# A change to a kernel

A Trainium2 kernel in raw Bass. Each change is traced through the code before it is run; then its result is given, and at the end why.

## The inputs

From the reference program:

~~~python
kernel_name = 'mk_conv_attn_hybrid_d2_conv_nchw256_r2_dcbaa4'
~~~

The reference program's inputs, by name, type and shape:

~~~text
x: float32 [4, 128, 32, 32]
L0_conv_Wq: float32 [16, 128]
L0_conv_bq: float32 [16]
L0_conv_Wk: float32 [16, 128]
L0_conv_bk: float32 [16]
L0_conv_Wv: float32 [128, 128]
L0_conv_bv: float32 [128]
L0_conv_gamma: float32 [1]
L1_attn_qkv_w: float32 [128, 2048]
L1_attn_qkv_b: float32 [2048]
L1_attn_lunchbox: float32 [128, 32]
L1_attn_proj_w: float32 [1024, 128]
L1_attn_proj_b: float32 [128]
L1_ffn_router_w: float32 [8, 128]
L1_ffn_w1: float32 [8, 341, 128]
L1_ffn_w2: float32 [8, 128, 341]
L1_ffn_w3: float32 [8, 341, 128]
~~~

## The kernel

This version passes the check below. Parts that the changes do not touch are left out, as marked.

~~~python
from contextlib import ExitStack
import concourse.bass as bass
from concourse import mybir
ALU = mybir.AluOpType
ACT = mybir.ActivationFunctionType
AX_X = mybir.AxisListType.X
F32 = mybir.dt.float32
F32R = mybir.dt.float32r
BF16 = mybir.dt.bfloat16
I32 = mybir.dt.int32
P = 128
C_IDENT = 0
# ... lines 13 to 16 left out
FFN_MAX = 72
# ... lines 18 to 22 left out
class Uses:
    def __init__(self, filled, drained, order):
        self.filled, self.drained = filled, drained
        self.at = {use: n for n, use in enumerate(order)}
        assert len(self.at) == len(order)
    def before(self, i, use, n=0):
        return self.at[use, i, n] + 1
    def after(self, i, use, n=0):
# ... lines 31 to 33 left out
def conv_attn_moe_kernel(nc, x, cst, tri, tokid, pad_ids, wqk, bqk, wvT, bvB, gammaB, wq, bq, lunch, wvD, bvD, wp, bpB,
                         routerT, w13, w2T, out):
    IMAGES, C, N = x.shape
    TILES = N // P
    TOKENS = IMAGES * N
    DQK = 16
    STACK = 4 * DQK
    HEADS = wp.shape[1]
    EXPERTS = routerT.shape[1]
    HID2 = w13.shape[2]
    HID = HID2 // 2
    CHUNK = -(-HID // 3)
    REGION = TOKENS + P
    EARLY_TILES = -(-(2 * (IMAGES - 1) * N - EXPERTS * (P - 1)) // P)
    FFN_TILES = 2 * TOKENS // P + EXPERTS - 1
    LATE_TILES = FFN_TILES - EARLY_TILES
# ... lines 50 to 52 left out
    HALVES = 2 * IMAGES
    SLOTS8 = 8
    EARLY_WORDS, LATE_WORDS = -(-EARLY_TILES // SLOTS8), -(-LATE_TILES // SLOTS8)
    H13 = 170
    W_A = HID2 // 2 + 1
    HALF = N // 2
# ... lines 59 to 62 left out
    y_dram = nc.dram_tensor("y_dram", [RESULTS, C], F32, kind="Internal").ap()
    with ExitStack() as ctx:
# ... lines 65 to 68 left out
        def sem(name):
            return ctx.enter_context(nc.semaphore(name))
# ... lines 71 to 80 left out
        wv_hi = sb("wv_hi", [P, HEADS * C], F32R)
# ... lines 82 to 95 left out
        qk_hi = sb("qk_hi", [P, N], F32R)
# ... lines 97 to 100 left out
        xt = sb("xt", [P, TILES, C])
# ... lines 102 to 113 left out
        ln1 = sb("ln1", [P, TILES, C])
        lnT = sb("lnT", [P, N])
        lnT_hi = sb("lnT_hi", [P, N], F32R)
        lnT_lo = sb("lnT_lo", [P, N], F32R)
# ... lines 118 to 129 left out
        t2 = sb("t2", [P, IMAGES * TILES, C])
        wp_raw = t2[:, (IMAGES - 1) * TILES:IMAGES * TILES, :]
# ... lines 132 to 149 left out
        gates = sb("gates", [P, 2, IMAGES * TILES])
        base = sb("base", [P, EXPERTS])
        tok = sb("tok", [P, 2 * TILES], I32)
        slots = sb("slots", [P, IMAGES, 2 * TILES], I32)
        counts = sb("counts", [1, EXPERTS])
        counts_i = sb("counts_i", [1, EXPERTS], I32)
        n_tiles, left = sb("n_tiles", [1, EXPERTS]), sb("left", [1, EXPERTS])
        some_ends, more_ends, ends = (sb(name, [1, EXPERTS]) for name in ("some_ends", "more_ends", "ends"))
        taken = sb("taken", [1, EXPERTS])
        offset, jump = sb("offset", [1, EXPERTS + 1]), sb("jump", [1, EXPERTS])
        past = sb("past", [1, EARLY_WORDS * SLOTS8, EXPERTS])
        expert_f, row_f = sb("expert_f", [1, EARLY_WORDS * SLOTS8]), sb("row_f", [1, EARLY_WORDS * SLOTS8])
        word_f = sb("word_f", [1, EARLY_WORDS])
# ... lines 163 to 168 stand in the diff
            assert used[0] <= TILES * N
            return spare[:, used[0] - cols:used[0]]
        w13_hi = place(W13).bitcast(F32R)
        x_rows = [place(XW) for _ in range(SLOTS8)]
        y_rows = [place(C) for _ in range(SLOTS8)]
# ... lines 174 to 186 stand in the diff
        def order_a(h):
            def next_image(i):
                return [("qk", i, 0), ("xt", i, 0), ("v", i, 0)] + [("scores", i, n) for n in range(TILES)] + [("rows", i, 0)]
            order, last = next_image(0), IMAGES - 1
            for i in range(IMAGES):
                if i > 0:
                    order += [("turned", i - 1, 1)] * (h == 1) + [("ln2", i - 1, h)] + [("route", i - 1, 0)] * (h == 0)
                if i < last:
                    order += next_image(i + 1)
# ... lines 196 to 199 left out
        def order_s(b):
            order = [("scores", 0, m) for m in range(K)]
            for i in range(IMAGES):
                order += [("rank", i - 1, 0)] * (i > 0 and b == 0) + [("vh", i, k) for k in range(HEADS // 2)]
                if i + 1 < IMAGES:
                    order += [("scores", i + 1, m) for m in range(K)]
            return order
        def order_c(b):
            return [use for i in range(IMAGES) for use in [("pv", i, k) for k in range(K)]
                    + [("ln1", i, 0), ("qsum" if b == 0 else "bias", i, 0), ("attn", i, 0)]]
        A = [Uses(sem(f"a_filled{h}"), sem(f"a_drained{h}"), order_a(h)) for h in range(2)]
        S = [Uses(sem(f"s_filled{b}"), sem(f"s_drained{b}"), order_s(b)) for b in range(2)]
        Cb = [Uses(sem(f"c_filled{b}"), sem(f"c_drained{b}"), order_c(b)) for b in range(2)]
        def routing(i, h):
            return (A[0], bank_a[0]) if i == IMAGES - 1 else (A[h], bank_a[h])
        def ranking(i):
            return (A[0], bank_a[0]) if i == IMAGES - 1 else (S[0], bank_s[0])
        stack_step, max_step = sem("stack_step"), sem("max_step")
        norm_step, gate_step = sem("norm_step"), sem("gate_step")
        rstd_ready, exp_ready = sem("rstd_ready"), sem("exp_ready")
        ids_added, ln2_copied = sem("ids_added"), sem("ln2_copied")
        xs_stored = [sem(f"xs_stored{i}") for i in range(IMAGES)]
        pads_made, surplus_stored, pads_placed, pads_stored = sem("pads_made"), sem("surplus_stored"), sem("pads_placed"), sem("pads_stored")
        STACK_STEPS, MAX_STEPS, NORM_STEPS, GATE_STEPS = 2, 4, 16, 23
        LN1_STEP, SECOND_STEP, BOTH_STEP, SLOT_STEP = 8, 6, 11, 15
        LN2_STEP = (12, 16)
        setup, den_ready, tok_step = sem("setup"), sem("den_ready"), sem("tok_step")
        heads_made, vh_high, lnT_high, lnT_low = sem("heads_made"), sem("vh_high"), sem("lnT_high"), sem("lnT_low")
        wv_turned, wv_high, g_step, bias_ready = sem("wv_turned"), sem("wv_high"), sem("g_step"), sem("bias_ready")
        G_STEPS = 3
        tables_ready, table_step, hidden_cleared = sem("tables_ready"), sem("table_step"), sem("hidden_cleared")
        w13_low = sem("w13_low")
        gathered = [sem(f"gathered{k}") for k in range(SLOTS8)]
# ... lines 233 to 239 stand in the diff
        out_kept, out_stored = sem("out_kept"), sem("out_stored")
        def at_least(eng, s, value):
            if not isinstance(value, int) or value > 0:
                eng.wait_ge(s, value)
        def gathered_value(t, k):
            return t // SLOTS8 * 16 + 16
        scattered_value = gathered_value
        ident = cst_s[:, C_IDENT:C_IDENT + P]
        block = ctx.enter_context(nc.Block())
        @block.sync
        def _(sp):
            sp.dma_start(xc[:], x[0]).then_inc(x_loaded, 16)
            sp.dma_start(wqk_s[:], wqk).then_inc(loaded["wqk"], 16)
            sp.dma_start(vec_s[:, 0:1], bqk).then_inc(loaded["wqk"], 16)
            sp.dma_start(vec_s[:, 1:2], gammaB).then_inc(loaded["wqk"], 16)
            sp.dma_start(cst_s[:], cst).then_inc(loaded["cst"], 16)
            sp.dma_start(tri_s[:], tri).then_inc(loaded["cst"], 16)
            sp.dma_start(wvT_s[:], wvT).then_inc(loaded["wv"], 16)
            sp.dma_start(bvB_s[:], bvB).then_inc(loaded["wv"], 16)
            for dst, src in ((wq_s, wq), (bq_s, bq), (lunch_s, lunch), (wvD_s, wvD), (bvD_s, bvD), (wp_raw, wp), (bpB_s, bpB)):
                sp.dma_start(dst if dst is wp_raw else dst[:], src).then_inc(loaded["attn"], 16)
            sp.dma_start(routerT_s[:], routerT).then_inc(loaded["router"], 16)
            sp.dma_start(tok[:], tokid).then_inc(loaded["tok"], 16)
            def load_x(i):
                sp.wait_ge(A[1].filled, A[1].full(i - 1, "v"))
                sp.dma_start(xc[:], x[bass.ds(i, 1)].rearrange("i c n -> c (i n)")).then_inc(x_loaded, 16)
            load_x(1)
            sp.wait_ge(pads_made, 1)
            sp.dma_start(xs_dram[SURPLUS:SURPLUS + EXPERTS * P, :].rearrange("(e p) c -> p e c", p=P), pads[:]).then_inc(surplus_stored, 16)
            sp.dma_start(w13_raw, w13.rearrange("p e h -> p (e h)")).then_inc(w13_loaded, 16)
            for i in range(2, IMAGES):
# ... lines 271 to 282 stand in the diff
                    sp.wait_ge(scattered[k], scattered_value(t - SLOTS8, k))
                sp.dma_start(x_rows[k], xs_dram[bass.ds(row, P), :]).then_inc(gathered[k], 16)
            for c in Cb:
                sp.wait_ge(c.filled, c.full(last, "pv", K - 1))
            for half, (first, tiles) in enumerate(((0, EARLY_TILES), (EARLY_TILES, LATE_TILES))):
                sp.wait_ge(tables_ready, half + 1)
                if half == 0:
                    sp.wait_ge(surplus_stored, 16)
                    for i in range(last):
                        sp.wait_ge(xs_stored[i], 2 * TILES * 16)
                else:
                    sp.wait_ge(xs_stored[last], 2 * TILES * 16)
                    sp.wait_ge(pads_stored, EXPERTS * 16)
                for j in range(0, tiles, 4):
                    some = min(4, tiles - j)
                    rows = nc.values_load_multi_w_load_instructions(tables[half][1][0:1, j:j + some], engines=[mybir.EngineType.SP],
                                                                    min_val=0, max_val=SURPLUS + (EXPERTS - 1) * P)[1]
                    for n in range(some):
                        load_rows(first + j + n, rows[n])
            for k in range(SLOTS8):
                sp.wait_ge(scattered[k], scattered_value((FFN_TILES - 1 - k) // SLOTS8 * SLOTS8 + k, k))
            for h in range(HALVES):
                for k in range(2):
                    rows = y_dram[k * TOKENS + h * HALF:k * TOKENS + (h + 1) * HALF, :]
                    sp.dma_start(y_in[:, h, k], rows.rearrange("(n p) c -> p n c", p=P)).then_inc(y_loaded[h], 16)
            for h in range(HALVES):
                sp.wait_ge(out_kept, h + 1)
                sp.dma_start(out[h // 2, :, h % 2 * HALF:(h % 2 + 1) * HALF], y_out[h]).then_inc(out_stored, 16)
            sp.wait_ge(out_stored, 16 * HALVES)
        @block.tensor
        def _(pe):
            def mm(bank, lhsT, rhs, start=True, stop=True):
                return nc.tensor.matmul(bank, lhsT, rhs, start=start, stop=stop)
            def project_qk(i):
                pe.wait_ge(x_loaded, i * 16 + 16)
                for h in range(2):
                    pe.wait_ge(A[h].drained, A[h].before(i, "qk"))
                    mm(bank_a[h][:, :], wqk_s[:], xc[:, h * HALF:(h + 1) * HALF]).then_inc(A[h].filled, 1)
            def project_xt(i):
                for h in range(2):
                    pe.wait_ge(A[h].drained, A[h].before(i, "xt"))
# ... lines 324 to 327 left out
            def project_v(i):
                for h in range(2):
                    pe.wait_ge(A[h].drained, A[h].before(i, "v"))
                    for j in range(4):
                        n = 4 * h + j
                        last = mm(bank_a[h][:, j * C:(j + 1) * C], xc[:, n * P:(n + 1) * P], wvT_s[:])
                    last.then_inc(A[h].filled, 1)
            def scores_by_query(i, n):
                if n == 0:
                    pe.wait_ge(stack_step, i * STACK_STEPS + (STACK_STEPS + 1))
                for h in range(2):
                    pe.wait_ge(A[h].drained, A[h].before(i, "scores", n))
                    mm(bank_a[h][:, :], q_stack[0:STACK, n * P:(n + 1) * P],
                       k_stack[0:STACK, h * HALF:(h + 1) * HALF]).then_inc(A[h].filled, 1)
            def max_rows(i):
                pe.wait_ge(max_step, i * MAX_STEPS + MAX_STEPS)
                for h in range(2):
                    pe.wait_ge(A[h].drained, A[h].before(i, "rows"))
# ... lines 346 to 348 left out
            def scores_by_key(i, m):
                if m == 0:
                    for h in range(2):
                        pe.wait_ge(A[h].drained, A[h].after(i, "rows"))
                s = S[m % 2]
                pe.wait_ge(s.drained, s.before(i, "scores", m // 2))
                for h in range(2):
                    last = mm(bank_s[m % 2][:, h * HALF:(h + 1) * HALF], k_stack[:, m * P:(m + 1) * P],
                              q_stack[:, h * HALF:(h + 1) * HALF])
                last.then_inc(s.filled, 1)
            def weigh_values(i, n):
# ... lines 360 to 364 left out
                for m in range(TILES):
                    last = mm(bank_c[n % 2][:, 0:VCOLS], probs[:, m, n * P:(n + 1) * P], v_ext[:, m, :],
# ... lines 367 to 372 left out
            def turn_ln1(i, h):
                pe.wait_ge(norm_step, i * NORM_STEPS + LN1_STEP // 2 * (h + 1))
                pe.wait_ge(Cb[h].drained, Cb[h].before(i, "ln1"))
                turn_half(bank_c[h], ln1, h).then_inc(Cb[h].filled, 1)
            def turn_wv():
                pe.wait_ge(loaded["attn"], 16 * 7)
                for h in range(2):
                    for j in range(4):
                        last = nc.tensor.transpose(bank_c[h][:, j * C:(j + 1) * C], wvD_s[:, 4 * h + j, :], ident)
                    last.then_inc(wv_turned, 1)
                nc.tensor.transpose(bank_s[0][:, 0:P], bpB_s[:], ident).then_inc(wv_turned, 1)
            def head_sums(i):
                for h in range(2):
                    pe.wait_ge(Cb[h].drained, Cb[h].after(i, "ln1"))
                for hd in range(HEADS):
                    last = mm(bank_c[0][:, 2 * hd:2 * hd + 2], wq_s[:, hd * P:(hd + 1) * P], ln1_sum[:, :])
                last.then_inc(Cb[0].filled, 1)
            def head_values(i, hd):
                s = S[hd % 2]
                pe.wait_ge(s.drained, s.before(i, "vh", hd // 2))
                if hd == 0:
                    pe.wait_ge(lnT_high, 2 * i + 2)
                for n, (w, t) in enumerate(((wv_hi, lnT_hi), (wv_lo, lnT_hi), (wv_hi, lnT_lo))):
                    if hd == 0 and n == 2:
                        pe.wait_ge(lnT_low, 2 * i + 2)
                    for h in range(2):
                        last = mm(bank_s[hd % 2][:, h * HALF:(h + 1) * HALF], w[:, hd * C:(hd + 1) * C], t[:, h * HALF:(h + 1) * HALF],
                                  start=(n == 0), stop=(n == 2))
                last.then_inc(s.filled, 1)
            def biases(i):
                pe.wait_ge(g_step, i * G_STEPS + G_STEPS)
                pe.wait_ge(Cb[1].drained, Cb[1].before(i, "bias"))
                mm(bank_c[1][:, 0:HEADS], wp_sum[:], g_bv[:]).then_inc(Cb[1].filled, 1)
            def project_heads(i, pair, ks):
                h, r = pair // 2, pair % 2
                if ks.start == 0:
                    for s in S:
                        pe.wait_ge(s.drained, s.after(i, "vh", pair))
                    if r == 0:
                        pe.wait_ge(Cb[h].drained, Cb[h].before(i, "attn"))
                dst = bank_c[h][:, r * 2 * P:(r + 1) * 2 * P]
                for k in ks:
                    for n, (w, v) in enumerate(((wp_hi, vh_hi), (wp_lo, vh_hi), (wp_hi, vh_lo))):
                        last = mm(dst, w[:, k, :], v[:, 2 * r:2 * r + 2, k * P:(k + 1) * P],
# ... lines 417 to 419 left out
            def turn_out(i, h):
                uses, bank = routing(i, h)
                pe.wait_ge(Cb[h].drained, Cb[h].after(i, "attn"))
# ... lines 423 to 432 left out
            def route(i, h):
# ... lines 434 to 437 left out
                for n in range(4 * h, 4 * h + 4):
                    last = mm(bank_a[0][:, n * EXPERTS:(n + 1) * EXPERTS], lnT[:, n * P:(n + 1) * P], routerT_s[:])
                if h == 1:
                    last.then_inc(A[0].filled, 1)
            def rank(i):
# ... lines 443 to 447 left out
                mm(bank[:, 0:W], tri_s[:, 0:P], flat, stop=False)
                for n in range(1, TILES):
                    mm(bank[:, n * EXPERTS:W], tri_s[:, P:2 * P], flat[:, 0:W - n * EXPERTS], start=False, stop=False)
                for n in range(TILES):
                    last = mm(bank[:, W:W + EXPERTS], tri_s[:, P:2 * P], both[:, n, :], start=False, stop=(n == TILES - 1))
# ... lines 453 to 506 left out
            pe.wait_ge(loaded["wqk"], 48)
            project_qk(0)
            pe.wait_ge(loaded["cst"], 32)
            project_xt(0)
            pe.wait_ge(loaded["wv"], 32)
# ... lines 512 to 520 left out
            pe.wait_ge(loaded["router"], 16)
            pe.wait_ge(heads_made, 7)
            image(0, first=True)
            for i in range(1, IMAGES - 1):
                image(i)
            image(IMAGES - 1, last=True)
            final = IMAGES - 1
            def turn_x(t, k):
                if t == 0:
                    pe.wait_ge(A[1].drained, A[1].after(IMAGES - 2, "ln2", 1))
                at_least(pe, x_lo_ready, t)
                pe.wait_ge(gathered[k], gathered_value(t, k))
                nc.tensor.transpose(bank_a[1][:, 0:P], x_rows[k][:, 0:C], ident).then_inc(x_turned, 1)
            def hidden13(t, k, e):
# ... lines 535 to 538 left out
                at_least(pe, hidden_ready, t - 1)
                hi, lo = x_hi[k % 2], x_lo[k % 2]
                for h, cols in enumerate((slice(0, W_A), slice(W_A, HID2))):
                    dst = bank_s[k % 2][:, H13 + cols.start:H13 + cols.stop]
                    for n, (x_part, w_part) in enumerate(((hi, w13_hi), (hi, w13_lo), (lo, w13_hi))):
                        last = mm(dst, x_part, w_part.rearrange("p (e h) -> p e h", h=HID2)[:, bass.ds(e, 1), cols].rearrange("p a h -> p (a h)"), start=(n == 0), stop=(n == 2))
                last.then_inc(h13_ready, 1)
            def turn_hidden(t, k):
                pe.wait_ge(hidden_ready, t + 1)
                if t == 0:
                    pe.wait_ge(Cb[0].drained, Cb[0].after(final, "attn"))
                at_least(pe, hiddenT_ready, t)
                for c in range(3):
                    last = nc.tensor.transpose(bank_c[0][0:CHUNK, c * P:(c + 1) * P], hidden[k % 2][:, c * CHUNK:(c + 1) * CHUNK], ident)
                last.then_inc(hidden_turned, 1)
            def result(t, k, e):
                pe.wait_ge(hiddenT_ready, t + 1)
                if t == 0:
                    pe.wait_ge(Cb[1].drained, Cb[1].after(final, "attn"))
# ... lines 558 to 565 stand in the diff
                bits = (EXPERTS - 1).bit_length()
                number = nc.values_load_multi_w_load_instructions(tables[half][0][0:1, word:word + 1], engines=[mybir.EngineType.PE],
                                                                  min_val=0, max_val=EXPERTS ** SLOTS8 - 1)[1][0]
                for j in range(min(SLOTS8, tiles - word * SLOTS8)):
                    experts[first + word * SLOTS8 + j] = (number >> (bits * j)) & (EXPERTS - 1)
            def tile(t):
                if t < EARLY_TILES and t % SLOTS8 == 0:
                    load_experts(0, 0, t // SLOTS8, EARLY_TILES)
                if t >= EARLY_TILES and (t - EARLY_TILES) % SLOTS8 == 0:
                    if t == EARLY_TILES:
                        pe.wait_ge(tables_ready, 2)
                    load_experts(1, EARLY_TILES, (t - EARLY_TILES) // SLOTS8, LATE_TILES)
                hidden13(t, t % SLOTS8, experts[t])
                if t + 2 < FFN_TILES:
                    turn_x(t + 2, (t + 2) % SLOTS8)
                if t >= 1:
                    turn_hidden(t - 1, (t - 1) % SLOTS8)
                if t >= 2:
                    result(t - 2, (t - 2) % SLOTS8, experts[t - 2])
            pe.wait_ge(tables_ready, 1)
            turn_x(0, 0)
# ... lines 587 to 593 stand in the diff
                    turn_out(final, 1)
                if t == 1:
                    turn_ln2(final, 0)
                if t == 4:
                    turn_ln2(final, 1)
                if t == 5:
                    for h in range(2):
                        route(final, h)
                if t == 10:
                    rank(final)
            turn_hidden(FFN_TILES - 1, (FFN_TILES - 1) % SLOTS8)
            for t in (FFN_TILES - 2, FFN_TILES - 1):
                result(t, t % SLOTS8, experts[t])
            for h in range(HALVES):
# ... lines 608 to 611 left out
                for j in range(4):
                    for k in range(2):
                        last = mm(bank_a[h % 2][:, j * P:(j + 1) * P], y_in[:, h, k, j, :], ident, start=(k == 0), stop=(k == 1))
                last.then_inc(y_turned, 1)
        @block.scalar
        def _(act):
            def stack_sums(i):
                for h in range(2):
                    act.wait_ge(A[h].filled, A[h].full(i, "qk"))
                    act.wait_ge(stack_step, i * STACK_STEPS + 1)
                    nc.scalar.activation(qk_hi[:, h * HALF:(h + 1) * HALF], bank_a[h][:, :], ACT.Identity, bias=vec_s[:, 0:1])
                    nc.scalar.activation(qk_sum[:, h * HALF:(h + 1) * HALF], bank_a[h][:, :], ACT.Identity,
                                         bias=vec_s[:, 0:1]).then_inc(A[h].drained, 1)
            def keep_xt(i):
                for h in range(2):
                    if not isinstance(i, int) or i > 0:
                        act.wait_ge(Cb[h].drained, Cb[h].after(i - 1, "pv", K - 1))
                    act.wait_ge(A[h].filled, A[h].full(i, "xt"))
                    nc.scalar.copy(xt[:, 4 * h:4 * h + 4, :], bank_a[h][:, :].rearrange("p (n c) -> p n c", c=C)).then_inc(A[h].drained, 1)
            def max_rows(i):
                for h in range(2):
                    act.wait_ge(A[h].filled, A[h].full(i, "rows"))
                    nc.scalar.copy(q_stack[STACK:STACK + 2, h * HALF:(h + 1) * HALF],
                                   bank_a[h][STACK:STACK + 2, :]).then_inc(A[h].drained, 1)
            def exps(i, m):
                s = S[m % 2]
                act.wait_ge(s.filled, s.full(i, "scores", m // 2))
                nc.scalar.activation(probs[:, m, :], bank_s[m % 2][:, :], ACT.Exp, scale=DQK ** -0.5).then_inc(s.drained, 1)
            def split_w13(part):
                act.wait_ge(w13_loaded, 16)
# ... lines 642 to 647 stand in the diff
                    nc.scalar.copy(wv_hi[:, h * HALF:(h + 1) * HALF], bank_c[h][:, :]).then_inc(wv_high, 1)
                act.wait_ge(wv_turned, 3)
                nc.scalar.copy(bp_col[:], bank_s[0][:, 0:1]).then_inc(wv_high, 1)
            def keep_ln1T(i):
                for h in range(2):
                    act.wait_ge(Cb[h].filled, Cb[h].full(i, "ln1"))
                    nc.scalar.copy(by_stride(lnT_hi, h), bank_c[h][:, :].rearrange("c (p k) -> c p k", k=HEADS)).then_inc(lnT_high, 1)
                for h in range(2):
                    act.wait_ge(lnT_low, 2 * i + h + 1)
                    nc.scalar.activation(lnT[:, h * HALF:(h + 1) * HALF], bank_c[h][:, :], ACT.Identity,
                                         accum_out=ln1_sum[:, h:h + 1]).then_inc(Cb[h].drained, 1)
            def keep_head_values(i):
                act.wait_ge(g_step, i * G_STEPS + 2)
                for hd in range(HEADS):
                    s = S[hd % 2]
                    act.wait_ge(s.filled, s.full(i, "vh", hd // 2))
# ... lines 664 to 669 stand in the diff
                nc.scalar.copy(lnT[:, h * HALF:(h + 1) * HALF], bank[:, :]).then_inc(uses.drained, 1)
            def copy_ln2(i, h):
                act.wait_ge(norm_step, i * NORM_STEPS + LN2_STEP[h])
                nc.scalar.copy(ln2x(i)[:, 1, 4 * h:4 * h + 4, 0:C], ln2x(i)[:, 0, 4 * h:4 * h + 4, 0:C]).then_inc(ln2_copied, 1)
            def gate_exps(i):
                act.wait_ge(gate_step, i * GATE_STEPS + SECOND_STEP)
                nc.scalar.activation(prob[:].rearrange("p n e -> p (n e)"), logit[:].rearrange("p n e -> p (n e)"), ACT.Exp)
                nc.scalar.activation(second[:], lesser[:], ACT.Exp).then_inc(exp_ready, 1)
            def image(i, first=False, last=False):
# ... lines 679 to 699 left out
            image(0, first=True)
            for i in range(1, IMAGES - 1):
                image(i)
            image(IMAGES - 1, last=True)
            def silu(t, k):
                act.wait_ge(h13_ready, t + 1)
                at_least(act, hidden_ready, t - 1)
                nc.scalar.activation(silu1[k % 2], bank_s[k % 2][:, H13:H13 + HID], ACT.Silu).then_inc(silu_ready, 1)
            def high_part(t, k):
# ... lines 709 to 714 stand in the diff
                    act.wait_ge(scattered[k], scattered_value(t, k) - 16)
                nc.scalar.copy(y_rows[k], bank_c[1][:, 0:C]).then_inc(y_kept, 1)
            last = IMAGES - 1
            def tile(t):
# ... lines 719 to 724 stand in the diff
            high_part(1, 1)
            for t in range(FFN_TILES):
                tile(t)
                if t == 1:
                    keep_ln2T(last, 0)
                    copy_ln2(last, 0)
                if t == 4:
                    keep_ln2T(last, 1)
# ... lines 733 to 738 stand in the diff
                act.wait_ge(y_loaded[h], 32)
                for j in range(4):
                    last = nc.scalar.activation(y_in[:, h, 1, j, :], y_in[:, h, 1, j, :], ACT.Copy, scale=gates[:, 1, 4 * h + j:4 * h + j + 1])
                last.then_inc(y_scaled, 1)
        @block.vector
        def _(dve):
            V = nc.vector
            def step(ins, s, start, n):
                ins.then_inc(s, 1)
# ... lines 748 to 750 left out
            def make_stacks(i):
                for h in range(2):
                    dve.wait_ge(A[h].drained, A[h].after(i, "qk"))
                for k, (dst, lo) in enumerate(((q_stack, 0), (k_stack, STACK))):
                    rows = slice(lo, lo + STACK)
                    V.scalar_tensor_tensor(out=dst[0:STACK, :], in0=qk_hi[rows, :].bitcast(F32), scalar=cst_s[rows, C_LOW:C_LOW + 1],
                                           in1=qk_sum[rows, :], op0=ALU.mult, op1=ALU.add).then_inc(stack_step, 1)
# ... lines 758 to 767 left out
            def negate_max(i):
# ... lines 769 to 774 left out
                V.tensor_tensor(max_cols[:, :, STACK + 1], neg_max[:], neg_max_hi[:].bitcast(F32), ALU.subtract).then_inc(max_step, 1)
            def attended(i, n):
# ... lines 777 to 779 left out
                V.reciprocal(rden[:, n:n + 1], bank_c[n % 2][:, C:VCOLS]).then_inc(den_ready, 1)
                dve.wait_ge(den_ready, s0 + 1)
                V.scalar_tensor_tensor(out=t1[:, n, :], in0=bank_c[n % 2][:, 0:C], scalar=rden[:, n:n + 1],
                                       in1=xt[:, n, :], op0=ALU.mult, op1=ALU.add).then_inc(c.drained, 1)
# ... lines 784 to 789 left out
            def normalise(i, src, dst, tiles, which):
                dve.wait_ge(rstd_ready, i * 4 + (which + 1))
                for n in range(tiles.start, tiles.stop):
                    last = V.tensor_scalar(dst[:, n, :], src(n), mean_var[:, n, 0:1], rstd[:, n:n + 1], ALU.subtract, ALU.mult)
# ... lines 794 to 800 left out
            def head_weights(i):
                s0 = i * G_STEPS
                dve.wait_ge(Cb[0].filled, Cb[0].full(i, "qsum"))
                V.tensor_reduce(qsum[:], bank_c[0][:, 0:2 * HEADS].rearrange("p (h t) -> p h t", t=2), AX_X, ALU.add).then_inc(Cb[0].drained, 1)
# ... lines 805 to 808 left out
            def low_lnT(i):
                for h in range(2):
                    dve.wait_ge(lnT_high, 2 * i + h + 1)
                    V.tensor_tensor(by_stride(lnT_lo, h), bank_c[h][:, :].rearrange("c (p k) -> c p k", k=HEADS),
                                    by_stride(lnT_hi, h).bitcast(F32), ALU.subtract).then_inc(lnT_low, 1)
            def low_head_values(i, hd):
                s = S[hd % 2]
                dve.wait_ge(vh_high, i * HEADS + (hd + 1))
                V.scalar_tensor_tensor(out=vh_lo[:, hd % RING, :], in0=bank_s[hd % 2][:, :], scalar=g_head[:, hd:hd + 1],
                                       in1=vh_hi[:, hd % RING, :].bitcast(F32), op0=ALU.mult, op1=ALU.subtract).then_inc(s.drained, 1)
            def keep_bias(i):
                dve.wait_ge(Cb[1].filled, Cb[1].full(i, "bias"))
                V.tensor_scalar(out_bias[:], bank_c[1][:, 0:HEADS], bp_col[:, 0:1], None, ALU.add).then_inc(Cb[1].drained, 1)
            def keep_outT(i, h):
                if h == 0:
                    dve.wait_ge(Cb[1].drained, Cb[1].after(i, "bias"))
                dve.wait_ge(Cb[h].filled, Cb[h].full(i, "attn"))
                V.tensor_tensor(outT[:, h * HALF:(h + 1) * HALF].rearrange("c (n p) -> c n p", p=P), bank_c[h][:, :].rearrange("c (n p) -> c n p", p=P),
# ... lines 827 to 837 left out
            def norm2(i, h):
                if h == 0:
# ... lines 840 to 842 left out
                    V.tensor_scalar(ln2x(i)[:, :, :, C].bitcast(I32), tok[:].rearrange("p (k n) -> p k n", k=2), float(i * N), None,
# ... lines 844 to 854 left out
            def shift_logits(i):
# ... lines 856 to 859 left out
                V.tensor_tensor(logit[:], psl, bcast_e(mx), ALU.subtract).then_inc(A[0].drained, 1)
# ... lines 861 to 870 left out
            def pick_second(i):
                at = gate_chain(i, 5)
                at(V.tensor_reduce(lesser[:], others[:], AX_X, ALU.max))
                at(V.tensor_tensor(others[:], others[:], bcast_e(lesser[:]), ALU.subtract))
                pick_equal_to_max(at, others[:], 1)
                at(V.tensor_tensor(both[:], pick[:, 0], pick[:, 1], ALU.add))
            def set_gates(i):
                at = gate_chain(i, SLOT_STEP)
                g = [gates[:, k, bass.ds(i * TILES, TILES)] for k in range(2)]
# ... lines 880 to 902 left out
            def split_w13(k):
                part = slice(4 * k * HID2, 4 * (k + 1) * HID2)
                dve.wait_ge(w13_parts, k + 1)
                V.tensor_tensor(w13_lo[:, part], w13_raw[:, part], w13_hi[:, part].bitcast(F32), ALU.subtract).then_inc(w13_low, 1)
# ... lines 907 to 916 left out
            def tile_table(half, n_words, start_of):
                words, rows = tables[half]
                T = n_words * SLOTS8
# ... lines 920 to 923 left out
                V.tensor_tensor(jump[:], offset[:, 1:EXPERTS + 1], offset[:, 0:EXPERTS], ALU.subtract)
# ... lines 925 to 929 left out
                then(V.tensor_scalar(rows[:], row_f[:, 0:T], offset[:, 0:1], None, ALU.add))
                then(V.scalar_tensor_tensor(out=expert_f[:, 0:T], in0=expert_f[:, 0:T], scalar=float(EXPERTS - 1),
                                            in1=cst_s[0:1, C_DIGIT:C_DIGIT + T], op0=ALU.min, op1=ALU.mult))
                then(V.tensor_reduce(word_f[:, 0:n_words], expert_f[:, 0:T].rearrange("p (g k) -> p g k", k=SLOTS8), AX_X, ALU.add))
                V.tensor_copy(words[:], word_f[:, 0:n_words]).then_inc(tables_ready, 1)
            def early_table():
                dve.wait_ge(S[0].drained, S[0].after(IMAGES - 2, "rank"))
                then(V.tensor_tensor(counts_i[:], base[0:1, :], regions[0:1, 0:EXPERTS], ALU.subtract))
# ... lines 938 to 940 left out
                tile_table(0, EARLY_WORDS, lambda: V.tensor_tensor(offset[:, 0:EXPERTS], n_tiles[:], ends[:], ALU.subtract))
                then(V.tensor_tensor(taken[:], n_tiles[:], ends[:], ALU.subtract))
                then(V.tensor_scalar(taken[:], taken[:], float(EARLY_TILES), 0.0, ALU.add, ALU.max))
                then(V.tensor_tensor(taken[:], taken[:], n_tiles[:], ALU.min))
            def late_counts():
                then(V.tensor_tensor(counts[:], base[0:1, :], regions[0:1, 0:EXPERTS], ALU.subtract))
# ... lines 947 to 949 left out
                then(V.tensor_tensor(left[:], n_tiles[:], taken[:], ALU.subtract))
                tile_ends(left)
                then(V.tensor_tensor(taken[:], taken[:], left[:], ALU.add))
            def late_table():
                tile_table(1, LATE_WORDS, lambda: V.tensor_tensor(offset[:, 0:EXPERTS], taken[:], ends[:], ALU.subtract))
            def place_pads():
                dve.wait_ge(A[0].drained, A[0].after(IMAGES - 1, "rank"))
                V.tensor_scalar(pad_slots[:], base[:], cst_s[:, C_ROW:C_ROW + 1], None, ALU.add).then_inc(pads_placed, 1)
            def image(i, first=False, last=False):
                half_a, half_b, t1_tile = slice(0, 4), slice(4, 8), lambda n: t1[:, n, :]
                for n in range(TILES):
# ... lines 961 to 969 left out
                    if n == 5:
                        if not first:
                            shift_logits(i - 1)
                        normalise(i, t1_tile, ln1, half_a, 0)
# ... lines 974 to 979 left out
                normalise(i, t1_tile, ln1, half_b, 1)
# ... lines 981 to 1024 left out
                if last:
                    V.memset(hidden[0][:, HID:3 * CHUNK], 0.0)
                    V.memset(hidden[1][:, HID:3 * CHUNK], 0.0).then_inc(hidden_cleared, 1)
# ... lines 1028 to 1033 left out
            dve.wait_ge(loaded["wqk"], 48)
            dve.wait_ge(loaded["cst"], 32)
            dve.wait_ge(loaded["wv"], 32)
# ... lines 1037 to 1046 left out
            dve.wait_ge(loaded["attn"], 16 * 7)
            dve.wait_ge(loaded["tok"], 16)
# ... lines 1049 to 1056 left out
            V.tensor_tensor(wp_lo[:], wp_raw, wp_hi[:].bitcast(F32), ALU.subtract).then_inc(heads_made, 1)
            dve.wait_ge(wv_high, 3)
            for h in range(2):
                V.tensor_tensor(wv_lo[:, h * HALF:(h + 1) * HALF], bank_c[h][:, :], wv_hi[:, h * HALF:(h + 1) * HALF].bitcast(F32), ALU.subtract).then_inc(heads_made, 1)
            image(0, first=True)
            for i in range(1, IMAGES - 1):
                image(i)
            image(IMAGES - 1, last=True)
            last = IMAGES - 1
            def low_part(t, k):
                dve.wait_ge(x_hi_ready, t + 1)
                V.tensor_tensor(x_lo[k % 2], bank_a[1][:, 0:P], x_hi[k % 2].bitcast(F32), ALU.subtract).then_inc(x_lo_ready, 1)
            def multiply(t, k):
# ... lines 1070 to 1085 stand in the diff
                tile(t)
                if t == 0:
                    linear_attended(last, 1)
                if t == 2:
                    norm2(last, 1)
                if t == 4:
                    set_gates(last - 1)
                if t == 5:
                    shift_logits(last)
# ... lines 1095 to 1097 left out
                    pick_second(last)
                if t == 10:
                    keep_ranks(last)
                    place_pads()
                if t == 11:
                    set_slots(last)
                if t == 13:
                    late_counts()
                if t == 15:
# ... lines 1107 to 1113 stand in the diff
                    n = 4 * h + j
                    last = V.scalar_tensor_tensor(out=y_in[:, h, 0, j, :], in0=y_in[:, h, 0, j, :], scalar=gates[:, 0, n:n + 1],
                                                  in1=t2[:, n, :], op0=ALU.mult, op1=ALU.add)
                last.then_inc(y_added, 1)
            def keep_out(h):
                dve.wait_ge(y_turned, h + 1)
                V.tensor_copy(y_out[h], bank_a[h % 2][:, :]).then_inc(out_kept, 1)
            for h in range(HALVES):
                add_first(h)
# ... lines 1123 to 1126 left out
        def _(pool):
            G = nc.gpsimd
            G.memset(minus_half[:], -0.5).then_inc(pool_made, 1)
            pool.wait_ge(pool_made, 1)
            def rstds(i, which):
                tiles, step_ready = slice(4 * (which % 2), 4 * (which % 2) + 4), (3, 7, 11, 15)[which]
                pool.wait_ge(norm_step, i * NORM_STEPS + step_ready)
                G.tensor_tensor(rstd[:, tiles], var_eps[:, tiles], minus_half[:, tiles], ALU.pow).then_inc(rstd_ready, 1)
            def scatter_rows(i, ks):
                pool.wait_ge(gate_step, i * GATE_STEPS + SLOT_STEP)
                pool.wait_ge(ids_added, i + 1)
                pool.wait_ge(norm_step, i * NORM_STEPS + NORM_STEPS)
                pool.wait_ge(ln2_copied, 2 * i + 2)
                for k in ks:
                    G.indirect_dma_start(xs_dram, bass.IndirectOffsetOnAxis(ap=slots[:, i, k:k + 1], axis=0),
# ... lines 1142 to 1147 stand in the diff
                        pool.wait_ge(den_ready, i * TILES + n + 1)
                        k = 2 * TILES - 4 + (1, 3, 6, 7).index(n)
                        scatter_rows(i - 2, range(k, k + 1))
                    if which is not None:
                        rstds(i, which)
                for hd in range(HEADS):
                    pool.wait_ge(vh_high, i * HEADS + hd + 1)
                    if i == IMAGES - 1:
                        scatter_rows(i - 1, range(2 * hd, 2 * hd + 2))
# ... lines 1157 to 1162 stand in the diff
                        k = HEADS + m // 2
                        scatter_rows(i - 1, range(k, k + 1))
                if i < IMAGES - 1:
                    rstds(i, 3)
            last = IMAGES - 1
            G.memset(pads[:], 0.0).then_inc(pool_made, 1)
            pool.wait_ge(loaded["cst"], 32)
            G.tensor_scalar(pad_id[:], cst_s[:, C_TILE:C_TILE + EXPERTS], float(P), cst_s[:, C_ROW:C_ROW + 1], ALU.mult, ALU.add).then_inc(pool_made, 1)
            pool.wait_ge(pool_made, 3)
            G.tensor_scalar(pads[:, :, C].bitcast(I32), pad_id[:], float(2 * TOKENS + EXPERTS * P), None, ALU.add).then_inc(pads_made, 1)
            pool.wait_ge(surplus_stored, 16)
            G.tensor_scalar(pads[:, :, C].bitcast(I32), pad_id[:], float(2 * TOKENS), None, ALU.add).then_inc(pool_made, 1)
            pool.wait_ge(pool_made, 4)
            for i in range(IMAGES):
                image(i)
            def scatter(t, k):
                pool.wait_ge(y_kept, t + 1)
                G.indirect_dma_start(y_dram, bass.IndirectOffsetOnAxis(ap=x_rows[k][:, C:C + 1].bitcast(I32), axis=0), y_rows[k], None).then_inc(scattered[k], 16)
            for t in range(FFN_TILES):
                if t == 0:
                    rstds(last, 3)
                scatter(t, t % SLOTS8)
# ... lines 1185 to 1190 left out
def host_layout(np, ml, d):
# ... lines 1192 to 1207 left out
    tok = np.arange(2)[:, None, None] * tokens + np.arange(tiles)[None, :, None] * P + np.arange(P)[None, None, :]
    tok = tok.reshape(2 * tiles, P).T.astype(np.int32)
    cst = np.concatenate([ident, low, np.tile(experts - e, (P, 1)), np.tile(e * tokens, (P, 1)), np.tile(np.arange(FFN_MAX), (P, 1)),
                          np.arange(P)[:, None], np.tile(float(experts) ** (np.arange(FFN_MAX) % 8), (P, 1)),
                          np.tile(np.arange(P), (P, 1)), np.tile(tok[0] // P + (images - 1) * n // P, (P, 1))], 1).astype(np.float32)
    rows = np.arange(P)
    pad = [np.tile(2 * tokens + P * k + rows, tokens // P) for k in range(experts)]
    pad += [2 * tokens + P * (experts + k) + rows for k in range(experts)]
# ... lines 1216 to 1218 left out
    w2 = np.transpose(f["L1_ffn_w2"], (2, 0, 1))
    w2p = np.zeros((3 * chunk, experts, c), np.float32)
    w2p[:hid] = w2
    return {
        "x": f["x"].reshape(images, c, n), "cst": cst, "tri": tri, "tokid": tok, "pad_ids": pad,
        "wqk": np.concatenate([f["L0_conv_Wq"].T] * 4 + [f["L0_conv_Wk"].T] * 4, 1),
# ... lines 1225 to 1232 left out
        "w2T": w2p.reshape(3, chunk, experts, c).transpose(1, 0, 2, 3),
    }
_ORDER = ["x", "cst", "tri", "tokid", "pad_ids", "wqk", "bqk", "wvT", "bvB", "gammaB", "wq", "bq", "lunch", "wvD", "bvD", "wp",
          "bpB", "routerT", "w13", "w2T"]
# ... lines 1237 to 1254 left out
~~~

## The check

Each version is built for the chip and then run in the instruction-level simulator with its race detector on. The run must end, and the outputs must be finite and agree with the reference within bounds. A version can fail by a data race, a semaphore race, a deadlock, NaN or inf, wrong values, a read of memory that it has not written, or a refusal by the build. The simulator fills memory that was never written with NaN and refuses most reads of bytes that still belong to an earlier tile. The race detector takes semaphore waits and drains, with what follows from them, as order. Queue order serves between TensorE's matmuls and transposes, except in the row-tile case below; on another engine it does not order a compute instruction's write after an earlier compute instruction's read, whatever the distance. It also counts as data races, when nothing orders them, two engines on one PSUM bank and 32-partition quadrant, reads included; two matmuls from different row tiles of one tiling mode into one bank and quadrant; and two Pool instructions in which different Q7 cores both read or both write the same 16 partitions, the cores being counted from each operand's start partition. A wait on an engine's compute instruction covers its earlier compute instructions. Most reads of SBUF or PSUM bytes last written under another tensor's name are refused, padding included.

## Change 1, to the kernel above

~~~diff
--- before.py
+++ after.py
@@ -163,6 +163,8 @@
         tables = [(sb(f"words{k}", [1, words], I32), sb(f"rows{k}", [1, words * SLOTS8], I32)) for k, words in enumerate((EARLY_WORDS, LATE_WORDS))]
         x_hi, x_lo = ([part[:, b * P:(b + 1) * P] for b in range(2)] for part in (lnT_hi, lnT_lo))
         w2_s = [wq_s[0:CHUNK, :].rearrange("p (e c) -> p e c", c=C), wvD_s[0:CHUNK], xc[0:CHUNK, :].rearrange("p (e c) -> p e c", c=C)]
+        w2_hi = [wv_hi[0:CHUNK, :].rearrange("p (e c) -> p e c", c=C), ln1[0:CHUNK].bitcast(F32R), xt[0:CHUNK].bitcast(F32R)]
+        w2_lo = [raw.bitcast(F32R) for raw in w2_s]
         spare, used = probs[:].rearrange("p m n -> p (m n)"), [0]
         def place(cols):
             used[0] += cols
@@ -174,13 +176,14 @@
         spent = v_ext[:].rearrange("p n c -> p (n c)")
         silu1 = [place(HID), spent[:, 0:HID]]
         hidden = [qk_sum[:, k * 3 * CHUNK:(k + 1) * 3 * CHUNK] for k in range(2)]
-        hiddenT = [qk_hi[:].bitcast(F32)[:, k * 3 * P:(k + 1) * 3 * P].rearrange("p (k n) -> p k n", n=P) for k in range(2)]
+        hiddenT_hi, hiddenT_lo = ([part[:, (2 + 3 * b) * P:(5 + 3 * b) * P].rearrange("p (k n) -> p k n", n=P) for b in range(2)]
+                                  for part in (lnT_hi, lnT_lo))
         y_in = probs[:].rearrange("p m n -> p (m n)").rearrange("p (h k n c) -> p h k n c", k=2, n=4, c=C)
         y_out = [place_of[:, 4 * h:4 * h + 4, :].rearrange("p n c -> p (n c)") for place_of in (t1[:], ln1[:], spent[:, 0:TILES * C].rearrange("p (n c) -> p n c", c=C), xt[:]) for h in range(2)]
         bank_a = [psum(f"bank_a{h}", [P, 512]) for h in range(2)]
         bank_s = [psum(f"bank_s{h}", [P, N]) for h in range(2)]
         bank_c = [psum(f"bank_c{h}", [P, 512]) for h in range(2)]
-        loaded = {n: sem(f"{n}_loaded") for n in ("cst", "wqk", "wv", "attn", "router", "w2", "tok")}
+        loaded = {n: sem(f"{n}_loaded") for n in ("cst", "wqk", "wv", "attn", "router", "tok")}
         x_loaded, w13_loaded, w13_parts = sem("x_loaded"), sem("w13_loaded"), sem("w13_parts")
         consts_made, pool_made = sem("consts_made"), sem("pool_made")
         K = TILES // 2
@@ -233,7 +236,9 @@
         scattered = [sem(f"scattered{k}") for k in range(SLOTS8)]
         x_turned, x_hi_ready, x_lo_ready = sem("x_turned"), sem("x_hi_ready"), sem("x_lo_ready")
         h13_ready, silu_ready, hidden_ready = sem("h13_ready"), sem("silu_ready"), sem("hidden_ready")
-        hidden_turned, hiddenT_ready = sem("hidden_turned"), sem("hiddenT_ready")
+        hidden_turned, hiddenT_high, hiddenT_ready = sem("hidden_turned"), sem("hiddenT_high"), sem("hiddenT_ready")
+        w2_high, w2_low = sem("w2_high"), sem("w2_low")
+        w2_loaded = [sem(f"w2_loaded{c}") for c in range(3)]
         y_ready, y_kept = sem("y_ready"), sem("y_kept")
         y_loaded = [sem(f"y_loaded{h}") for h in range(HALVES)]
         y_added, y_scaled, y_turned = sem("y_added"), sem("y_scaled"), sem("y_turned")
@@ -271,12 +276,12 @@
                 load_x(i)
             last = IMAGES - 1
             sp.wait_ge(A[1].filled, A[1].full(last, "v"))
-            sp.dma_start(w2_s[2], w2T[:, 2]).then_inc(loaded["w2"], 16)
+            sp.dma_start(w2_s[2], w2T[:, 2]).then_inc(w2_loaded[2], 16)
             sp.wait_ge(wv_high, 3)
             sp.wait_ge(heads_made, 7)
-            sp.dma_start(w2_s[1], w2T[:, 1]).then_inc(loaded["w2"], 16)
+            sp.dma_start(w2_s[1], w2T[:, 1]).then_inc(w2_loaded[1], 16)
             sp.wait_ge(Cb[0].filled, Cb[0].full(last, "qsum"))
-            sp.dma_start(w2_s[0], w2T[:, 0]).then_inc(loaded["w2"], 16)
+            sp.dma_start(w2_s[0], w2T[:, 0]).then_inc(w2_loaded[0], 16)
             def load_rows(t, row):
                 k = t % SLOTS8
                 if t >= SLOTS8:
@@ -558,8 +563,10 @@
                 at_least(pe, y_kept, t)
                 for c in range(3):
                     rows = min(CHUNK, HID - c * CHUNK)
-                    last = mm(bank_c[1][:, 0:C], hiddenT[k % 2][0:rows, c, :],
-                              w2_s[c][0:rows, bass.ds(e, 1), :].rearrange("p a c -> p (a c)"), start=(c == 0), stop=(c == 2))
+                    hi, lo = hiddenT_hi[k % 2], hiddenT_lo[k % 2]
+                    for n, (h_part, w_part) in enumerate(((hi, w2_hi), (hi, w2_lo), (lo, w2_hi))):
+                        last = mm(bank_c[1][:, 0:C], h_part[0:rows, c, :], w_part[c][0:rows, bass.ds(e, 1), :].rearrange("p a c -> p (a c)"),
+                                  start=(c == 0 and n == 0), stop=(c == 2 and n == 2))
                 last.then_inc(y_ready, 1)
             experts = {}
             def load_experts(half, first, word, tiles):
@@ -587,7 +594,7 @@
             turn_x(1, 1)
             pe.wait_ge(w13_low, 2)
             pe.wait_ge(hidden_cleared, 1)
-            pe.wait_ge(loaded["w2"], 48)
+            pe.wait_ge(w2_low, 3)
             for t in range(FFN_TILES):
                 tile(t)
                 if t == 0:
@@ -642,6 +649,9 @@
                 for c in Cb:
                     act.wait_ge(c.filled, c.full(IMAGES - 1, "pv", K - 1))
                 nc.scalar.copy(w13_hi[:, part], w13_raw[:, part]).then_inc(w13_parts, 1)
+            def split_w2(c):
+                act.wait_ge(w2_loaded[c], 16)
+                nc.scalar.copy(w2_hi[c], w2_s[c]).then_inc(w2_high, 1)
             def keep_wv():
                 for h in range(2):
                     act.wait_ge(wv_turned, h + 1)
@@ -664,6 +674,8 @@
                     nc.scalar.activation(vh_hi[:, hd % RING, :], bank_s[hd % 2][:, :], ACT.Copy, scale=g_head[:, hd:hd + 1]).then_inc(vh_high, 1)
                     if i == IMAGES - 1 and hd in (1, 4):
                         split_w13(slice(4 * (hd // 4) * HID2, 4 * (hd // 4 + 1) * HID2))
+                    if i == IMAGES - 1 and hd >= 5:
+                        split_w2((2, 1, 0)[hd - 5])
             def keep_ln2T(i, h):
                 uses, bank = routing(i, h)
                 act.wait_ge(uses.filled, uses.full(i, "ln2", h))
@@ -709,6 +721,10 @@
                 act.wait_ge(x_turned, t + 1)
                 at_least(act, h13_ready, t - 1)
                 nc.scalar.copy(x_hi[k % 2], bank_a[1][:, 0:P]).then_inc(x_hi_ready, 1)
+            def high_hiddenT(t, k):
+                act.wait_ge(hidden_turned, t + 1)
+                at_least(act, y_ready, t - 1)
+                nc.scalar.copy(hiddenT_hi[k % 2][0:CHUNK], bank_c[0][0:CHUNK, 0:3 * P].rearrange("p (k n) -> p k n", n=P)).then_inc(hiddenT_high, 1)
             def keep_y(t, k):
                 act.wait_ge(y_ready, t + 1)
                 if not isinstance(t, int) or t >= SLOTS8:
@@ -719,6 +735,8 @@
                 silu(t, t % SLOTS8)
                 if t + 2 < FFN_TILES:
                     high_part(t + 2, (t + 2) % SLOTS8)
+                if t >= 1:
+                    high_hiddenT(t - 1, (t - 1) % SLOTS8)
                 if t >= 2:
                     keep_y(t - 2, (t - 2) % SLOTS8)
             high_part(0, 0)
@@ -733,6 +751,7 @@
                     copy_ln2(last, 1)
                 if t == 8:
                     gate_exps(last)
+            high_hiddenT(FFN_TILES - 1, (FFN_TILES - 1) % SLOTS8)
             for t in (FFN_TILES - 2, FFN_TILES - 1):
                 keep_y(t, t % SLOTS8)
             for h in range(HALVES):
@@ -1070,16 +1089,16 @@
                 dve.wait_ge(silu_ready, t + 1)
                 at_least(dve, hidden_turned, t - 1)
                 V.tensor_tensor(hidden[k % 2][:, 0:HID], silu1[k % 2], bank_s[k % 2][:, H13 + HID:H13 + HID2], ALU.mult).then_inc(hidden_ready, 1)
-            def keep_hiddenT(t, k):
-                dve.wait_ge(hidden_turned, t + 1)
-                at_least(dve, y_ready, t - 1)
-                V.tensor_copy(hiddenT[k % 2][0:CHUNK], bank_c[0][0:CHUNK, 0:3 * P].rearrange("p (k n) -> p k n", n=P)).then_inc(hiddenT_ready, 1)
+            def low_hiddenT(t, k):
+                dve.wait_ge(hiddenT_high, t + 1)
+                V.tensor_tensor(hiddenT_lo[k % 2][0:CHUNK], bank_c[0][0:CHUNK, 0:3 * P].rearrange("p (k n) -> p k n", n=P),
+                                hiddenT_hi[k % 2][0:CHUNK].bitcast(F32), ALU.subtract).then_inc(hiddenT_ready, 1)
             def tile(t):
                 multiply(t, t % SLOTS8)
                 if t + 2 < FFN_TILES:
                     low_part(t + 2, (t + 2) % SLOTS8)
                 if t >= 1:
-                    keep_hiddenT(t - 1, (t - 1) % SLOTS8)
+                    low_hiddenT(t - 1, (t - 1) % SLOTS8)
             low_part(0, 0)
             low_part(1, 1)
             for t in range(FFN_TILES):
@@ -1107,7 +1126,7 @@
                     late_table()
                 if t == 18:
                     set_gates(last)
-            keep_hiddenT(FFN_TILES - 1, (FFN_TILES - 1) % SLOTS8)
+            low_hiddenT(FFN_TILES - 1, (FFN_TILES - 1) % SLOTS8)
             def add_first(h):
                 dve.wait_ge(y_loaded[h], 32)
                 for j in range(4):
@@ -1142,6 +1161,9 @@
                                          ln2x(i)[:, k // TILES, k % TILES, :], None).then_inc(xs_stored[i], 16)
             def place_pad(e):
                 G.indirect_dma_start(xs_dram, bass.IndirectOffsetOnAxis(ap=pad_slots[:, e:e + 1], axis=0), pads[:, e, :], None).then_inc(pads_stored, 16)
+            def low_w2(n, c):
+                pool.wait_ge(w2_high, n + 1)
+                G.tensor_tensor(w2_lo[c], w2_s[c], w2_hi[c].bitcast(F32), ALU.subtract).then_inc(w2_low, 1)
             def image(i):
                 for n, which in ((1, None), (3, 0), (6, 1), (7, None)):
                     if i >= 2:
@@ -1157,6 +1179,9 @@
                     elif i >= 1:
                         scatter_rows(i - 1, range(hd, hd + 1))
                 rstds(i, 2)
+                if i == IMAGES - 1:
+                    for n, c in enumerate((2, 1, 0)):
+                        low_w2(n, c)
                 if 1 <= i < IMAGES - 1:
                     for m in range(1, TILES, 2):
                         pool.wait_ge(S[1].drained, S[1].after(i + 1, "scores", m // 2))
~~~

### Trace

1. Hunks in order.
- Setup: `w2_hi` = `wv_hi`, `ln1`, `xt`, rows 0:CHUNK. `w2_lo` = `w2_s` bitcast.
- `hiddenT` leaves `qk_hi` for `hiddenT_hi/lo` in `lnT_hi/lnT_lo`; `loaded["w2"]` goes.
- Semaphores: `hiddenT_high`, `w2_high`, `w2_low`, three `w2_loaded`.
- SP: each w2 DMA gets its own semaphore.
- PE: `result` has nine matmuls into `bank_c[1]`, and waits `w2_low` 3.
- ACT: `split_w2` at hd 5, 6, 7 of the last image; `high_hiddenT` inside and after the tile loop.
- DVE: `keep_hiddenT` becomes `low_hiddenT`.
- Pool: `low_w2` after `rstds(i, 2)` of the last image.

2. Shapes. `H13 + W_A` = 170 + 342 = 512 fits the bank split, which implies HID2 = 682, HID = 341, CHUNK = 114. The chunks use 114, 114 and 113 rows. `hiddenT` b=0 covers columns 256:640 and b=1 covers 640:1024. `x_hi` holds 0:256. N is 1024, so nothing overlaps or runs out. `w2_hi[c]` is [114, 8, 128] for all three, matching `w2_s[c]`. No SBUF tensor is added, and the semaphores grow by five.

3. Does the DMA order feed `split_w2`? hd 5 takes c=2, hd 6 takes c=1, hd 7 takes c=0. SP issues c=2 after `A[1].full(last, "v")`, c=1 after `wv_high` 3 and `heads_made` 7, and c=0 after `full(last, "qsum")`. ACT has already waited `g_step, i * G_STEPS + 2`, which lies after qsum on DVE. None of the three DMAs needs anything that ACT does after hd 4. Each has one semaphore and one wait of 16, so no increments mix. No cycle.

4. Is `xt` free at hd 5? Its printed reader is `attended` (`in1=xt[:, n, :]`) on DVE. The `g_step` wait covers earlier DVE instructions, including `attended(last, 7)`. The earlier ACT writes by `keep_xt` are ordered through those reads. Free as far as printed.

5. Is `wv_hi` free at hd 7? `split_w2(0)` follows the activation that waited `s.full(i, "vh", 3)` on S[1]. That increment sits on the last matmul of head 7, after all reads of `wv_hi`; the Trainium skill's TensorE page states that MATMULs complete in program order. DVE's read for `wv_lo` precedes the `heads_made` count on which PE waits. Closed.

6. Is `ln1` free at hd 6? `turn_ln1` on PE reads it; ACT waited those fills in `keep_ln1T`. `linear_attended(last, 1)` runs on DVE at t == 0, and its body is left out. If it took its residual from `ln1`, it would read what `split_w2(1)` wrote. Printed evidence: the end result adds `in1=t2[:, n, :]`, while ln2 lives separately in `ln2x`, so the second residual is taken before the norm. By the same form the first residual is `t1`, which the change avoids. That is an inference about an omitted line; no printed line reads `ln1` late.

7. `low_w2` on Pool. It waits `w2_high` n+1, with n = 0, 1, 2 for c = 2, 1, 0, the order in which ACT increments. ACT's read of `w2_s[c]` is therefore done before Pool overwrites it in place. The DMA write is ordered through ACT. Input and output have identical patterns, so each element is read before its own write. All operands are SBUF and start at partition 0, so Q7 cores do not cross. The bytes stay under the same tensor names. The output has dtype F32R, as DVE's `lnT_lo` and `w13_lo` splits use; the Trainium skill does not say anything against it on GpSimd.

8. Could the PE wait on `w2_low` 3 form a cycle? Pool reaches `low_w2` after `scatter_rows(last - 1)` and `rstds(last, 2)`. The scatters depend on routing of the previous image, which gathering of tile 0 already requires through `xs_stored`. `rstds(last, 2)` needs `norm_step` 11 of the last image, from half 0 of the linear attention. Only half 1 is deferred to t == 0, on both PE and DVE, so half 0 lies before PE's wait. DVE may next stand at `low_part(0)`, which needs `turn_x(0)`; PE issues that before `w2_low`. ACT's `split_w2` is inside `keep_head_values`. No cycle found.

9. Tile loop, t = 0, 1. PE `tile(1)` runs `turn_hidden(0)`, giving `hidden_turned` 1. ACT `high_hiddenT(0)` waits 1 and gives `hiddenT_high` 1. DVE `low_hiddenT(0)` waits 1 and gives `hiddenT_ready` 1. PE `result(0)` in `tile(2)` waits 1. For b=0 and b=1 the first writes have no `y_ready` wait, but the `hidden_turned` wait covers PE's last reads of `lnT_hi` and `lnT_lo` in `head_values`. DVE's old read of `lnT_hi` was before those.

10. Middle trip, t = 9. ACT: `silu(9)`, `high_part(11)`, `high_hiddenT(8)` waiting `hidden_turned` 9 and `y_ready` 7, then `keep_y(7)`. `y_ready` 7 means `result(6)` finished, the last reader of slot 0. PE `tile(9)`: `turn_x(11)` needs `x_lo_ready` 11 from DVE `tile(8)`; `turn_hidden(8)` needs `hidden_ready` 9 and `hiddenT_ready` 8, the latter from DVE `tile(8)`; `result(7)` needs `hiddenT_ready` 8 and `y_kept` 7, the latter from ACT `tile(8)`. All are earlier or independent.

11. Does `low_hiddenT` need the removed `y_ready` wait? It waits `hiddenT_high` t+1, and ACT had waited `y_ready` t-1 for that copy, so the order follows transitively. `result` waits `hiddenT_ready`, which comes after `hiddenT_high`, so the high part is also covered.

12. Is there a bank conflict in `bank_c[0]`? PE writes, ACT reads after `hidden_turned`, DVE reads after `hiddenT_high`, and PE writes again after `hiddenT_ready` t. The PSUM page of the Trainium skill makes even two reads collide, and here the two reads are serial. The read region 0:114 by 384 is fully written by the three transposes.

13. `result`: start only at c=0, n=0, and stop at c=2, n=2. This is one group over [P, 128] in `bank_c[1]`, guarded by `y_kept`. The products hi·hi, hi·lo and lo·hi give near-fp32 accuracy. All operands are F32R and written as F32R. Rows 0:113 in the last chunk match on both sides, and all use row group start 0.

14. Last trips. ACT calls `high_hiddenT(FFN_TILES - 1)` before the last two `keep_y`. PE calls the last `turn_hidden`, then the results, the second of which needs `y_kept` FFN_TILES-1 from ACT's first `keep_y`. DVE calls `low_hiddenT` in between. `high_hiddenT` needs `y_ready` FFN_TILES-2, given by the result of tile FFN_TILES-3 inside the loop. It completes.

15. `y_out` overwrites `ln1` and `xt` on DVE. `keep_out` waits `y_turned`, which PE increments after all `result` reads, and PE had waited on Pool through `w2_low`. Closed.

16. Weighing: no printed line yields a fault. The riskiest new access is `split_w2(1)` writing `ln1` before the deferred half of the linear attention; the printed order closes it for `turn_ln1` via `Cb[h].full(i, "ln1")`, and the pre-norm form suggests that the residual is `t1`. Next is the reuse of `wv_hi`, closed by `s.full(i, "vh", hd // 2)`. The forecast is a pass, with `ln1` as the main remaining doubt.

Verdict before the run: it passes the check (chance of passing: 77 in 100).

### Result

The version passed the check.

## Why change 1 passed

A near version failed with a semaphore race:

~~~text
SemaphoreRace: Activation (I-7799) waits for semaphore $105 w2_loaded >= 16, which can be met by SP (I-79) (incremented it to 16) and also by SP (I-84) (incremented it to 48): on hardware the wait may pass after either.
~~~

From that version to this one:

~~~diff
--- before.py
+++ after.py
@@ -184,5 +184,5 @@
         bank_s = [psum(f"bank_s{h}", [P, N]) for h in range(2)]
         bank_c = [psum(f"bank_c{h}", [P, 512]) for h in range(2)]
-        loaded = {n: sem(f"{n}_loaded") for n in ("cst", "wqk", "wv", "attn", "router", "w2", "tok")}
+        loaded = {n: sem(f"{n}_loaded") for n in ("cst", "wqk", "wv", "attn", "router", "tok")}
         x_loaded, w13_loaded, w13_parts = sem("x_loaded"), sem("w13_loaded"), sem("w13_parts")
         consts_made, pool_made = sem("consts_made"), sem("pool_made")
@@ -239,4 +239,5 @@
         hidden_turned, hiddenT_high, hiddenT_ready = sem("hidden_turned"), sem("hiddenT_high"), sem("hiddenT_ready")
         w2_high, w2_low = sem("w2_high"), sem("w2_low")
+        w2_loaded = [sem(f"w2_loaded{c}") for c in range(3)]
         y_ready, y_kept = sem("y_ready"), sem("y_kept")
         y_loaded = [sem(f"y_loaded{h}") for h in range(HALVES)]
@@ -276,10 +277,10 @@
             last = IMAGES - 1
             sp.wait_ge(A[1].filled, A[1].full(last, "v"))
-            sp.dma_start(w2_s[2], w2T[:, 2]).then_inc(loaded["w2"], 16)
+            sp.dma_start(w2_s[2], w2T[:, 2]).then_inc(w2_loaded[2], 16)
             sp.wait_ge(wv_high, 3)
             sp.wait_ge(heads_made, 7)
-            sp.dma_start(w2_s[1], w2T[:, 1]).then_inc(loaded["w2"], 16)
+            sp.dma_start(w2_s[1], w2T[:, 1]).then_inc(w2_loaded[1], 16)
             sp.wait_ge(Cb[0].filled, Cb[0].full(last, "qsum"))
-            sp.dma_start(w2_s[0], w2T[:, 0]).then_inc(loaded["w2"], 16)
+            sp.dma_start(w2_s[0], w2T[:, 0]).then_inc(w2_loaded[0], 16)
             def load_rows(t, row):
                 k = t % SLOTS8
@@ -649,6 +650,6 @@
                     act.wait_ge(c.filled, c.full(IMAGES - 1, "pv", K - 1))
                 nc.scalar.copy(w13_hi[:, part], w13_raw[:, part]).then_inc(w13_parts, 1)
-            def split_w2(c, n):
-                act.wait_ge(loaded["w2"], 16 * n)
+            def split_w2(c):
+                act.wait_ge(w2_loaded[c], 16)
                 nc.scalar.copy(w2_hi[c], w2_s[c]).then_inc(w2_high, 1)
             def keep_wv():
@@ -675,5 +676,5 @@
                         split_w13(slice(4 * (hd // 4) * HID2, 4 * (hd // 4 + 1) * HID2))
                     if i == IMAGES - 1 and hd >= 5:
-                        split_w2((2, 1, 0)[hd - 5], hd - 4)
+                        split_w2((2, 1, 0)[hd - 5])
             def keep_ln2T(i, h):
                 uses, bank = routing(i, h)
~~~

`split_w2(c)` starts before all three weight loads must have landed. SP issues the loads for `w2_s[2]`, `w2_s[1]` and `w2_s[0]` with waits on other engines between them, but never waits for one load to complete before issuing the next, so several can be in flight. The lines that keep this right are `w2_loaded = [sem(f"w2_loaded{c}") for c in range(3)]` and `act.wait_ge(w2_loaded[c], 16)`: each counter has one DMA and one full value.

The near version put all three loads on one counter and waited `16 * n`. Its message shows the first wait, `>= 16`, being met by SP I-79, which brings the counter to 16, and also by SP I-84, which brings it to 48. I-84 is likely the last of the three loads. The deciding rule is in the message and on the DMA page: a DMA runs on up to 16 engines that finish independently, so with two DMAs in flight on one semaphore an intermediate total does not show whose bytes landed. On a chip the early copy could then read stale weights (not run).

The kernel before the change shared the counter safely, because its only wait was `pe.wait_ge(loaded["w2"], 48)`, the sum of all three loads.

The trace in hindsight. Step 3 decided the point that the near version got wrong: "Each has one semaphore and one wait of 16, so no increments mix". Step 16 nevertheless ranked the write to `ln1` as the riskiest access and did not name the shared counter.

Recounted: the semaphores grow by 6 − 1 = 5, and the trips at t = 9 and at the end hold.

Step 6 rested on the omitted body of `linear_attended`, and step 4 on printed readers alone; the pass settles both, since the detector found no race on `ln1` or `xt` and the outputs agree with the reference. Step 2 took HID2 = 682 from an assumed sum of 512; the pass fits that but does not prove it. The F32R output on GpSimd in step 7 was accepted by the build.

To carry over. When a change replaces one wait for the total of several DMAs with waits for the single loads, check that each load that can be in flight with another has its own semaphore.
